# A change to a kernel

A Trainium2 kernel in raw Bass. Each change is traced through the code before it is run; then its result is given, and at the end why.

## The inputs

From the reference program:

~~~python
kernel_name = 'mk_audio_tower_d1_tok_audfeat512_r4_e2ca60'
~~~

The reference program's inputs, by name, type and shape:

~~~text
x: float32 [32, 750, 32]
L0_tok_W: float32 [128, 512]
L0_tok_b: float32 [128]
L0_attn_init_states: float32 [4, 64]
L0_attn_A: float32 [64, 64]
L0_attn_B: float32 [128, 256]
L0_attn_C: float32 [256, 128]
L0_attn_D: float32 [128, 128]
L0_ffn_gate_w: float32 [8, 128]
L0_ffn_biases: float32 [8]
L0_ffn_w1: float32 [8, 128, 256]
L0_ffn_w3: float32 [8, 128, 256]
L0_ffn_w2: float32 [8, 256, 128]
L0_ffn_sw1: float32 [128, 256]
L0_ffn_sw3: float32 [128, 256]
L0_ffn_sw2: float32 [256, 128]
~~~

## The kernel

This version passes the check below. Parts that the changes do not touch are left out, as marked.

~~~python
import math
from contextlib import ExitStack
import concourse.bass as bass
from concourse import mybir
F32 = mybir.dt.float32
BF16 = mybir.dt.bfloat16
I32 = mybir.dt.int32
U32 = mybir.dt.uint32
ALU = mybir.AluOpType
ACT = mybir.ActivationFunctionType
AX_X = mybir.AxisListType.X
P = 128
RING = 4
class Tile:
    def __init__(self, rnd, j, ring=RING):
        self.index = j if isinstance(rnd, int) else rnd * ring + j
        self.slot = j % ring
        self.turn = rnd + j // ring
        self.static = isinstance(rnd, int)
def wait_for(eng, sem, count):
    if isinstance(count, int) and count <= 0:
        return
    eng.wait_ge(sem, count)
def audio_tower_kernel(nc, x, tok_w, tok_b, init_states, a_mat, b_mat, c_mat, d_mat, gate_w, gate_b,
                       w1, w3, w2, sw1, sw3, sw2, out):
    B, T, F = x.shape
    D, PF = tok_w.shape
    HEADS, DH = init_states.shape
    E, _, HID = w1.shape
    STRIDE = PF // F // 2
    CH = STRIDE * F
    L = (T - 2 * STRIDE) // STRIDE + 1
    STEPS = P // B
    TILES = L // STEPS
    NH = CH // P
    NPAIR = HEADS * DH // P
    REGION = 1 << (TILES * P + 2 * P - 1).bit_length()
    RTILES = REGION // P
    RW = P + 4
    XR = 16
    WORD = 8
    NT = 2 * TILES + E - 1
    TOKENS = TILES * P
    PAD_RADIX = 1 << (TOKENS).bit_length()
    COLS = -(-(NT + 2) // WORD) * WORD
    LATE_BANKS = 2
    PER_BANK = 4
    EARLY = TILES - LATE_BANKS * PER_BANK
    EARLY_SPANS = [(n * EARLY // 5, (n + 1) * EARLY // 5) for n in range(5)]
    LATE_SPANS = [(EARLY + n * PER_BANK, EARLY + (n + 1) * PER_BANK) for n in range(LATE_BANKS)]
    SPANS = EARLY_SPANS[:3] + LATE_SPANS[:1] + EARLY_SPANS[3:4] + LATE_SPANS[1:] + EARLY_SPANS[4:]
    assert D == P and B * STEPS == P and TILES * STEPS == L and CH == NH * P and NPAIR * P == HEADS * DH
    E2 = math.exp(2.0)
    EPS = 1e-5
    with ExitStack() as ctx:
        def sb(name, shape, dt=F32):
            return ctx.enter_context(nc.sbuf_tensor(name, shape, dt))
        def ps(name, shape, dt=F32):
            return ctx.enter_context(nc.psum_tensor(name, shape, dt))
        def sem(name):
            return ctx.enter_context(nc.semaphore(name))
        ident = sb("ident", [P, P])
# ... lines 63 to 85 left out
        XT = sb("XT", [P, RING, NPAIR, P])
# ... lines 87 to 127 left out
        t_exp = sb("t_exp", [1, COLS])
        t_first = sb("t_first", [1, COLS])
        t_valid = sb("t_valid", [1, COLS])
        t_row = sb("t_row", [1, COLS])
        e_pair = sb("e_pair", [1, COLS // 2])
        e_four = sb("e_four", [1, COLS // 4])
        row_words = sb("row_words", [1, COLS // 2 - 1], I32)
        expert_words = sb("expert_words", [1, COLS // 8], I32)
        sig = sb("sig", [P, TILES, 2])
        sig_sum = sb("sig_sum", [P, TILES])
        sig_inv = sb("sig_inv", [P, TILES])
        prob = sb("prob", [P, TILES, 2])
        sw13 = sb("sw13", [P, 2, HID])
        sw2_sb = sb("sw2_sb", [P, 2, D])
        w_all = sb("w_all", [P, E, 2 * HID + 2 * D])
        xg = sb("xg", [P, XR, RW])
        xgT = sb("xgT", [P, 4, P])
        w_now = sb("w_now", [P, 3, 2 * HID + 2 * D])
        act_h = sb("act_h", [P, 2, 2 * P])
        hid = sb("hid", [P, 2, 2, P])
        yo = sb("yo", [P, XR, D])
        weigh = xT[:, :, :].rearrange("p q n -> p (q n)")[:, 0:2 * (TILES - EARLY) * P].rearrange("p (k j n) -> p k j n", j=2, n=P)
        yin = xin[:, 0:L, :].rearrange("p (k j c) f -> p k j (c f)", k=TILES, j=2)
        rows_bank = ps("rows_bank", [P, 512])
        tok_ps = ps("tok_ps", [P, 512])
        uT_ps = ps("uT_ps", [P, 512])
        V_ps = ps("V_ps", [P, NPAIR, 256])
        xtok_ps = ps("xtok_ps", [P, 512])
        xsT_ps = ps("xsT_ps", [P, NPAIR, 256])
        y_ps = ps("y_ps", [P, 512])
        n_ps = ps("n_ps", [P, 512])
        up_ps = (tok_ps, y_ps)
        down_ps = (uT_ps, n_ps)
        rows_ps = (xtok_ps, rows_bank)
        hidT_ps = (V_ps[:, :, :].rearrange("p a b -> p (a b)"), xsT_ps[:, :, :].rearrange("p a b -> p (a b)"))
        shared_ring = (tok_ps, hidT_ps[0], hidT_ps[1], y_ps)
        late_ps = (tok_ps, y_ps)
        shared_down_ps = rows_ps
        V = V_ps[:, :, 0:P]
        XSP = xsT_ps[:, :, 0:P]
        routed = nc.dram_tensor("routed", [E * REGION + P, RW], F32, kind="Internal").ap()
        results = nc.dram_tensor("results", [2 * TOKENS, D], F32, kind="Internal").ap()
        names = ("waits_passed w_loaded w_turned tok_b_loaded small_loaded late_loaded table_warm consts_made ad_zeroed ident_zeroed ident_made x0_loaded gate_loaded "
                 "set_done set_copied set_vec "
                 "tok_done uT_done even_done odd_done xtok_done xsT_done y_done nT_done gate_done rank_done "
                 "xT_ready uT_copied even_copied odd_copied xsT_copied nT_copied std1_ready std2_ready "
                 "h_ready stats1_ready mom1_ready inv1_ready u_ready rowmax_ready rowinv_ready xs_ready "
                 "h2_ready stats2_ready mom2_ready inv2_ready xn_ready shift2_ready "
                 "biased_ready scores_read top_ready topi_ready pick_ready oh_ready "
                 "ranked_ready rank_read pickrank_ready slots_ready out_stored "
                 "ffn_loaded spare_padded pads_ready padded tables_made table_ready sig_ready prob_ready "
                 "sup_done sact_ready shid_ready sout_done sadded up_done act_ready hid_ready w_placed out_done yo_ready "
                 "xgT_done xgT_copied mid_ready fin_ready weigh_ready mixed late_fin").split()
        S = type("S", (), {n: sem(n) for n in names})
        sent_back = [sem(f"sent_back{i}") for i in range(XR)]
        xg_loaded = [sem(f"xg_loaded{i}") for i in range(XR)]
        yin_loaded = {span: sem(f"yin_loaded{span[0]}") for span in SPANS}
        X_GROUPS = [(0, 5), (5, 9), (9, 13), (13, 17)] + [(n, min(n + 16, L + 1)) for n in range(17, L + 1, 16)]
        x_loaded = [sem(f"x_loaded{i}") for i in range(len(X_GROUPS))]
        scattered = [sem(f"scattered{i}") for i in range(RING)]
        by_quarter = x[:, 0:(L + 1) * STRIDE, :].rearrange("b (n g s) f -> g b n (s f)", g=STEPS, s=NH)
        CONSTS = 16
        ROW_RADIX = RTILES * E
        TOWER_LOOP = (RING, 2, 5, 2)
        block = ctx.enter_context(nc.Block())
        def run_steps(eng, step, last, loop=TOWER_LOOP, start=0):
            ring, first, end, shift = loop
            for s in range(start, first * ring + shift):
                step(0, s)
            with eng.Fori(first, end) as rnd:
                for s in range(shift, shift + ring):
                    step(rnd, s)
            for s in range(end * ring + shift, last + 1):
                step(0, s)
        def unrolled_steps(step, first, last):
            for s in range(first, last + 1):
                step(0, s)
        def wait_alone(eng, sem, count):
            wait_for(eng, sem, count)
            if not isinstance(count, int):
                eng.sem_inc(S.waits_passed, 1)
        def tile(rnd, s, lag, tiles=TILES, ring=RING):
            if isinstance(rnd, int) and not 0 <= s - lag < tiles:
                return None
            return Tile(rnd, s - lag, ring)
        def shared_up_bank(k):
            return shared_ring[k % 4] if k < EARLY else hidT_ps[k % 2]
        def load_word(eng, w):
            return eng.value_load(expert_words[0:1, w:w + 1], min_val=0, max_val=E ** WORD - 1)
        def expert(k, in_words):
            return in_words[(k + 2) // WORD] // E ** ((k + 2) % WORD) % E
        by_step = out.rearrange("b (k c) d -> c b k d", c=STEPS)
        def store_steps(eng, k0, k1, steps):
            for c in steps:
                eng.dma_start(by_step[c, :, k0:k1, :], h2_all[c * B:(c + 1) * B, k0:k1, :]).then_inc(S.out_stored, 16)
        def store_results(eng, steps):
            def store_early(span):
                eng.wait_ge(S.fin_ready, span[1])
                store_steps(eng, *span, steps)
            def store_late(n):
                eng.wait_ge(S.late_fin, n + 1)
                store_steps(eng, *LATE_SPANS[n], steps)
            for span in EARLY_SPANS[:4]:
                store_early(span)
            store_late(0)
            store_early(EARLY_SPANS[4])
            store_late(1)
        @block.sync
        def _(sp):
            def load(group):
                n0, n1 = X_GROUPS[group]
                for g in range(STEPS):
                    sp.dma_start(xin[g * B:(g + 1) * B, n0:n1, :], by_quarter[g, :, n0:n1, :]).then_inc(x_loaded[group], 16)
            load(0)
            sp.dma_start(tok_b_bc[:], tok_b.unsqueeze(0).to_broadcast([P, D])).then_inc(S.tok_b_loaded, 16)
            load(1)
            sp.dma_start(x0[:], init_states.rearrange("h d -> (h d)").rearrange("(q p) -> p q", p=P), allow_slow_non_contiguous=True).then_inc(S.x0_loaded, 16)
            load(2)
            load(3)
            sp.dma_start(c_sb[:, :, :], c_mat.rearrange("(q p) d -> p q d", p=P)).then_inc(S.late_loaded, 16)
            sp.dma_start(d_sb[:], d_mat).then_inc(S.late_loaded, 16)
            for group in range(4, len(X_GROUPS)):
                load(group)
            sp.dma_start(sw13[:, 0, :], sw1).then_inc(S.ffn_loaded, 16)
            sp.dma_start(sw13[:, 1, :], sw3).then_inc(S.ffn_loaded, 16)
            sp.dma_start(sw2_sb[:, :, :], sw2.rearrange("(q p) d -> p q d", p=P)).then_inc(S.ffn_loaded, 16)
            sp.dma_start(w_all[:, :, 0:HID], w1.rearrange("e p h -> p e h")).then_inc(S.ffn_loaded, 16)
            sp.dma_start(w_all[:, :, HID:2 * HID], w3.rearrange("e p h -> p e h")).then_inc(S.ffn_loaded, 16)
            for q in range(2):
                sp.dma_start(w_all[:, :, 2 * HID + q * D:2 * HID + (q + 1) * D], w2[:, q * P:(q + 1) * P, :].rearrange("e p d -> p e d")).then_inc(S.ffn_loaded, 16)
            sp.wait_ge(S.consts_made, CONSTS)
            sp.dma_start(routed[E * REGION - P:E * REGION, :], pad_row[:]).then_inc(S.spare_padded, 16)
# ... lines 260 to 266 left out
            sp.wait_ge(S.table_ready, 2)
            sp.wait_ge(S.ffn_loaded, 16 * 7)
            for r in range(RING):
                sp.wait_ge(scattered[r], 32 * len(range(r, TILES, RING)))
            sp.wait_ge(S.padded, 16 * E)
            sp.wait_ge(S.spare_padded, 16)
            for k in range(NT):
# ... lines 274 to 277 left out
                if k >= XR:
                    sp.wait_ge(sent_back[t.slot], t.turn * 16)
                    sp.wait_ge(S.xgT_done, k - XR + 1)
                sp.dma_start(xg[:, t.slot, :], routed[bass.ds(picked[k % 2] * P, P), :]).then_inc(xg_loaded[t.slot], 16)
            for r in range(XR):
                sp.wait_ge(sent_back[r], 16 * len(range(r, NT, XR)))
            by_tile = results.rearrange("(k p j) d -> p k j d", p=P, j=2)
            for k0, k1 in SPANS:
                sp.dma_start(yin[:, k0:k1, :, :], by_tile[:, k0:k1, :, :]).then_inc(yin_loaded[k0, k1], 16)
            store_results(sp, range(0, STEPS // 2))
            sp.wait_ge(S.out_stored, 16 * STEPS * len(SPANS))
        @block.gpsimd
        def _(pool):
            pool.memset(ad[:], 0.0).then_inc(S.ad_zeroed, 1)
            pool.memset(ident[:], 0.0).then_inc(S.ident_zeroed, 1)
            pool.wait_ge(S.ident_zeroed, 1)
            pool.affine_select(out=ident[:], in_=ident[:], compare_op=ALU.not_equal, fill=1.0, base=0,
                               pattern=[[-1, P]], channel_multiplier=1).then_inc(S.ident_made, 1)
            pool.memset(tri[:], 1.0).then_inc(S.consts_made, 1)
            pool.memset(ones[:], 1.0).then_inc(S.consts_made, 1)
            pool.iota(iota8[:], [[1, E]], base=0, channel_multiplier=0, allow_small_or_imprecise_dtypes=True).then_inc(S.consts_made, 1)
            pool.iota(base[:], [[REGION, E]], base=0, channel_multiplier=0, allow_small_or_imprecise_dtypes=True).then_inc(S.consts_made, 1)
            pool.memset(uT[:, 0, 0:B], 0.0).then_inc(S.consts_made, 1)
            pool.memset(XT[:, RING - 1, :, :], 0.0).then_inc(S.consts_made, 1)
            pool.iota(tag_all[:, :, :], [[2 * P, TILES], [1, 2]], base=0, channel_multiplier=2).then_inc(S.consts_made, 1)
            pool.iota(tile_no[:], [[1, COLS]], base=-2, channel_multiplier=0, allow_small_or_imprecise_dtypes=True).then_inc(S.consts_made, 1)
            pool.iota(region_at[:], [[REGION, E]], base=0, channel_multiplier=0, allow_small_or_imprecise_dtypes=True).then_inc(S.consts_made, 1)
            pool.memset(upto[:, :, :], 1.0).then_inc(S.consts_made, 1)
            pool.memset(pad_row[:], 0.0).then_inc(S.consts_made, 1)
# ... lines 307 to 320 left out
            for k in range(NT):
                pool.wait_ge(S.yo_ready, k + 1)
                pool.indirect_dma_start(out=results, out_offset=bass.IndirectOffsetOnAxis(ap=xg[:, k % XR, D:D + 1].bitcast(I32), axis=0),
                                        in_=yo[:, k % XR, :], in_offset=None, bounds_check=2 * TOKENS - 1,
                                        oob_is_err=False).then_inc(sent_back[k % XR], 16)
        @block.tensor
        def _(pe):
            pe.wait_ge(S.ident_made, 1)
            pe.wait_ge(S.w_turned, 2)
            for q in range(2 * NH):
                ins = pe.transpose(tok_ps[:, q * P:(q + 1) * P], w_turned[:, q * P:(q + 1) * P], ident[:])
            ins.then_inc(S.set_done, 1)
            def turn_small():
                pe.wait_ge(S.small_loaded, 16 * 3)
                pe.transpose(y_ps[:, 0:P], ad[:], ident[:])
                for q in range(NPAIR):
                    ins = pe.transpose(y_ps[:, (1 + q) * P:(2 + q) * P], b_sb[:, q, :], ident[:])
                ins.then_inc(S.set_done, 1)
            def square():
                pe.wait_ge(S.set_copied, 3)
                pe.matmul(y_ps[:, 0:P], adT[:], ad[:], start=True, stop=True)
                for q in range(NPAIR):
                    ins = pe.matmul(y_ps[:, (1 + q) * P:(2 + q) * P], bT[:, q, :], ad[:], start=True, stop=True)
                ins.then_inc(S.set_done, 1)
            def turn_gate():
                pe.wait_ge(S.gate_loaded, 16 * 2)
                pe.transpose(rows_bank[:, 0:E], gate_raw[:], ident[0:E, 0:E]).then_inc(S.set_done, 1)
            def logits(t):
                if t:
                    wait_for(pe, S.nT_copied, t.index + 1)
                    if t.index == 0:
                        pe.wait_ge(S.set_copied, 5)
                    pe.matmul(n_ps[:, 2 * P:2 * P + E], nT_all[:, t.index, :], gateT[:], start=True, stop=True).then_inc(S.gate_done, 1)
            def odd_part(t):
                if t:
                    wait_for(pe, S.even_copied, t.index + 1)
                    pe.matmul(V[:, :, P // 2:P], a2d[:], XT[:, t.slot, :, 0:P // 2], start=False, stop=True,
                              skip_group_check=True).then_inc(S.odd_done, 1)
            def project(t):
                if t:
                    wait_for(pe, S.xsT_copied, t.index + 1)
                    wait_for(pe, S.h2_ready, t.index)
                    if t.static and t.index == 0:
                        pe.wait_ge(S.late_loaded, 16 * 2)
                    for q in range(NPAIR):
                        pe.matmul(y_ps[:, 0:D], xsT[:, q, :], c_sb[:, q, :], start=q == 0, stop=False)
                    pe.matmul(y_ps[:, 0:D], uT[:, t.slot, B:B + P], d_sb[:], start=False, stop=True).then_inc(S.y_done, 1)
            def step(rnd, s):
                if t := tile(rnd, s, 5):
                    wait_for(pe, S.xs_ready, t.index + 1)
                    wait_for(pe, S.xsT_copied, t.index)
                    for q in range(NPAIR):
                        ins = pe.transpose(XSP[:, q, :], xs[:, q * P:(q + 1) * P], ident[:])
                    ins.then_inc(S.xsT_done, 1)
                if t := tile(rnd, s, 4):
                    wait_for(pe, S.odd_copied, t.index + 1)
                    wait_for(pe, S.xs_ready, t.index)
                    for q in range(NPAIR):
                        ins = pe.transpose(xtok_ps[:, q * P:(q + 1) * P], XT[:, t.slot, q, :], ident[:])
                    ins.then_inc(S.xtok_done, 1)
                if t := tile(rnd, s, 3):
                    wait_for(pe, S.uT_copied, t.index + 1)
                    wait_for(pe, S.odd_copied, t.index)
                    if t.static and t.index == 0:
                        pe.wait_ge(S.set_copied, 4)
                    for q in range(NPAIR):
                        pe.matmul(V[:, q, :], b_sb[:, q, :], uT[:, t.slot, B:B + P], start=q == 0, stop=False, skip_group_check=True)
                    for q in range(NPAIR):
                        pe.matmul(V[:, q, :], ba[:, q, :], uT[:, t.slot, 0:P], start=False, stop=False, skip_group_check=True)
                    prev = (t.slot - 1) % RING
                    if t.static and t.index == 0:
                        pe.wait_ge(S.set_vec, 1)
                        pe.matmul(V[:, :, 0:B], ad[:], XT[:, prev, :, P - B:P], start=False, stop=False, skip_group_check=True)
                    pe.matmul(V[:, :, 0:P // 2], a2d[:], XT[:, prev, :, P // 2:P], start=False, stop=False,
                              skip_group_check=True).then_inc(S.even_done, 1)
                if t := tile(rnd, s, 7):
                    wait_for(pe, S.xn_ready, t.index + 1)
                    wait_for(pe, S.scores_read, t.index)
                    pe.transpose(n_ps[:, 0:P], send[:, t.index, 0, 0:D], ident[:]).then_inc(S.nT_done, 1)
                if t := tile(rnd, s, 8):
                    wait_for(pe, S.oh_ready, t.index + 1)
                    wait_for(pe, S.uT_copied, min(t.index + 6, TILES) if t.static else t.index + 6)
                    pe.matmul(uT_ps[:, P:P + E], tri[:], oh[:], start=True, stop=True)
                    pe.matmul(uT_ps[:, P + E:P + 2 * E], ones[:], oh[:], start=True, stop=True).then_inc(S.rank_done, 1)
                if t := tile(rnd, s, 1):
                    wait_for(pe, S.xT_ready, t.index + 1)
                    wait_for(pe, S.h_ready, t.index)
                    if t.static and t.index == 0:
                        pe.wait_ge(S.set_copied, 1)
                    for q in range(2 * NH):
                        off = t.index * P + (q // NH) * B
                        ins = pe.matmul(tok_ps[:, 0:D], xT[:, q % NH, off:off + P], wT[:, q, :], start=q == 0, stop=q == 2 * NH - 1)
                    ins.then_inc(S.tok_done, 1)
                if s >= TILES + 2:
                    odd_part(tile(rnd, s, 3))
                    project(tile(rnd, s, 5))
                    logits(tile(rnd, s, 7))
                    return
                logits(tile(rnd, s, 7))
                odd_part(tile(rnd, s, 3))
                if t := tile(rnd, s, 2):
                    wait_for(pe, S.u_ready, t.index + 1)
                    wait_for(pe, S.rank_read, t.index - 5)
                    pe.transpose(uT_ps[:, 0:P], u[:, t.slot, :], ident[:]).then_inc(S.uT_done, 1)
                project(tile(rnd, s, 5))
            turn_small()
# ... lines 427 to 431 left out
            unrolled_steps(step, 2, TILES + 2)
            pe.wait_ge(S.ffn_loaded, 16 * 7)
            def up(ps_bank, weights, xT_ap):
                for w in range(2):
                    for q in range(2):
                        at = (2 * w + q) * P
                        ins = pe.matmul(ps_bank[:, at:at + P], weights[:, w, q * P:(q + 1) * P], xT_ap, start=True, stop=True)
                return ins
            def shared_up(k):
                ahead = 4 if k < EARLY else 2
                wait_for(pe, S.shid_ready, k - ahead + 1)
                up(shared_up_bank(k), sw13, nT_all[:, k, :]).then_inc(S.sup_done, 1)
            def shared_down(k):
                pe.wait_ge(S.shid_ready, k + 1)
                pe.wait_ge(S.sadded, max(k - 1, 0))
                for q in range(2):
                    ins = pe.matmul(shared_down_ps[k % 2][:, 0:D], hid[:, k % 2, q, :], sw2_sb[:, q, :], start=q == 0, stop=q == 1)
                ins.then_inc(S.sout_done, 1)
            def shared(first, end, begun=0):
                for k in range(first, end):
                    if k >= first + begun:
                        shared_up(k)
                    if k > first:
                        shared_down(k - 1)
                shared_down(end - 1)
            pe.wait_ge(S.h_ready, TILES)
            shared_up(0)
            step(0, TILES + 3)
            pe.wait_ge(S.odd_copied, TILES)
            shared_up(1)
            step(0, TILES + 4)
            pe.wait_ge(S.xsT_copied, TILES)
            shared_up(2)
            step(0, TILES + 5)
            pe.wait_ge(S.h2_ready, TILES)
            shared_up(3)
            step(0, TILES + 6)
            step(0, TILES + 7)
            pe.wait_ge(S.xs_ready, TILES)
            for k in range(EARLY):
                if 4 <= k + 3 < EARLY:
                    shared_up(k + 3)
                shared_down(k)
            pe.wait_ge(S.sadded, EARLY)
            for sm in (S.h_ready, S.h2_ready, S.scores_read, S.rank_read):
                pe.wait_ge(sm, TILES)
            def transpose_rows(t):
                wait_for(pe, xg_loaded[t.slot], (t.turn + 1) * 16)
                wait_for(pe, S.xgT_copied, t.index - 1)
                pe.transpose(rows_ps[t.slot % 2][:, 0:P], xg[:, t.slot, 0:D], ident[:]).then_inc(S.xgT_done, 1)
            def step(s):
                if t := tile(0, s, 0, NT, XR):
                    wait_for(pe, S.xgT_copied, t.index + 1)
                    wait_for(pe, S.w_placed, t.index + 1)
                    wait_for(pe, S.hid_ready, t.index - 1)
                    for q in range(4):
                        ins = pe.matmul(up_ps[t.index % 2][:, q * P:(q + 1) * P], w_now[:, t.index % 3, q * P:(q + 1) * P],
                                        xgT[:, t.index % 4, :], start=True, stop=True)
                    ins.then_inc(S.up_done, 1)
                if t := tile(0, s, -2, NT, XR):
                    transpose_rows(t)
                if t := tile(0, s, 1, NT, XR):
                    wait_for(pe, S.hid_ready, t.index + 1)
                    wait_for(pe, S.yo_ready, t.index - 1)
                    for q in range(2):
                        ins = pe.matmul(down_ps[t.index % 2][:, 0:D], hid[:, t.index % 2, q, :], w_now[:, t.index % 3, 2 * HID + q * D:2 * HID + (q + 1) * D],
                                        start=q == 0, stop=q == 1)
                    ins.then_inc(S.out_done, 1)
            pe.wait_ge(S.table_ready, 2)
            transpose_rows(Tile(0, 0, XR))
            transpose_rows(Tile(0, 1, XR))
            for s in range(NT + 1):
                step(s)
            pe.wait_ge(S.hid_ready, NT)
            def late_down(k):
                pe.wait_ge(S.shid_ready, k + 1)
                n, at = (k - EARLY) // PER_BANK, (k - EARLY) % PER_BANK * P
                for q in range(2):
                    ins = pe.matmul(late_ps[n][:, at:at + D], hid[:, k % 2, q, :], sw2_sb[:, q, :],
                                    start=at == 0 and q == 0, stop=False, skip_group_check=True)
                ins.then_inc(S.sout_done, 1)
            for k in range(EARLY, TILES):
                shared_up(k)
                if k > EARLY:
                    late_down(k - 1)
            late_down(TILES - 1)
            pe.wait_ge(S.weigh_ready, 2 * (TILES - EARLY))
            for n, span in enumerate(LATE_SPANS):
                pe.wait_ge(yin_loaded[span], 16)
                for k in range(*span):
                    at = (k - EARLY) % PER_BANK * P
                    for j in range(2):
                        ins = pe.matmul(late_ps[n][:, at:at + D], weigh[:, k - EARLY, j, :], yin[:, k, j, :],
                                        start=False, stop=j == 1, skip_group_check=True)
                ins.then_inc(S.mixed, 1)
        @block.scalar
        def _(act):
            def copy(o, i, scale=1.0):
                return act.activation(o, i, ACT.Copy, scale=scale)
            act.dma_start(w_raw[:], tok_w).then_inc(S.w_loaded, 16)
            act.wait_ge(S.ad_zeroed, 1)
            for hp in range(2):
                act.dma_start(ad[hp * DH:(hp + 1) * DH, hp * DH:(hp + 1) * DH], a_mat).then_inc(S.small_loaded, 16)
            act.dma_start(b_sb[:, :, :], b_mat.rearrange("d (q m) -> d q m", q=NPAIR)).then_inc(S.small_loaded, 16)
            act.wait_ge(S.consts_made, 3)
            act.activation(warm[:], iota8[:, 0:1], ACT.Sqrt, bias=EPS).then_inc(S.table_warm, 1)
            act.wait_ge(S.set_done, 1)
            copy(wT[:, :, :], tok_ps[:, :].rearrange("p (q d) -> p q d", q=2 * NH)).then_inc(S.set_copied, 1)
            act.dma_start(gate_raw[:], gate_w).then_inc(S.gate_loaded, 16)
            act.dma_start(gate_b_bc[:], gate_b.unsqueeze(0).to_broadcast([P, E])).then_inc(S.gate_loaded, 16)
            def copy_even(t):
                if t:
                    wait_for(act, S.even_done, t.index + 1)
                    copy(XT[:, t.slot, :, 0:P // 2], V[:, :, 0:P // 2]).then_inc(S.even_copied, 1)
            def copy_normed(t):
                if t:
                    wait_for(act, S.nT_done, t.index + 1)
                    copy(nT_all[:, t.index, :], n_ps[:, 0:P]).then_inc(S.nT_copied, 1)
            def step(rnd, s):
                if t := tile(rnd, s, 5):
                    wait_for(act, S.xsT_done, t.index + 1)
                    copy(xsT[:, :, :], XSP, scale=E2).then_inc(S.xsT_copied, 1)
                if s >= TILES + 2:
                    copy_even(tile(rnd, s, 3))
                    copy_normed(tile(rnd, s, 7))
                if t := tile(rnd, s, 2):
                    wait_for(act, S.mom1_ready, t.index + 1)
                    act.activation(std1[:], mom1[:, 1:2], ACT.Sqrt, bias=EPS).then_inc(S.std1_ready, 1)
                if t := tile(rnd, s, 6):
                    wait_for(act, S.mom2_ready, t.index + 1)
                    act.activation(std2[:], mom2[:, 1:2], ACT.Sqrt, bias=EPS).then_inc(S.std2_ready, 1)
                if s < TILES + 2:
                    copy_even(tile(rnd, s, 3))
                    copy_normed(tile(rnd, s, 7))
                if t := tile(rnd, s, 3):
                    wait_for(act, S.odd_done, t.index + 1)
                    copy(XT[:, t.slot, :, P // 2:P], V[:, :, P // 2:P]).then_inc(S.odd_copied, 1)
                if t := tile(rnd, s, 2):
                    wait_for(act, S.uT_done, t.index + 1)
                    copy(uT[:, t.slot, B:B + P], uT_ps[:, 0:P])
                    copy(uT[:, (t.slot + 1) % RING, 0:B], uT_ps[:, P - B:P]).then_inc(S.uT_copied, 1)
                if t := tile(rnd, s, 6):
                    wait_for(act, S.shift2_ready, t.index + 1)
                    h2 = h2_all[:, t.index, :].unsqueeze(1).to_broadcast([P, 2, D])
                    act.activation(send[:, t.index, :, 0:D], h2, ACT.Identity, bias=shift2[:], scale=inv2[:]).then_inc(S.xn_ready, 1)
            step(0, 0)
            step(0, 1)
            act.wait_ge(S.set_done, 2)
            copy(adT[:], y_ps[:, 0:P]).then_inc(S.set_copied, 1)
            copy(bT[:, :, :], y_ps[:, P:3 * P].rearrange("p (q d) -> p q d", q=NPAIR)).then_inc(S.set_copied, 1)
            act.wait_ge(S.set_done, 3)
            copy(a2d[:], y_ps[:, 0:P])
            copy(ba[:, :, :], y_ps[:, P:3 * P].rearrange("p (q d) -> p q d", q=NPAIR)).then_inc(S.set_copied, 1)
            act.wait_ge(S.set_done, 4)
            copy(gateT[:], rows_bank[:, 0:E]).then_inc(S.set_copied, 1)
            unrolled_steps(step, 2, TILES + 6)
            act.activation(warm[:], iota8[:, 0:1], ACT.Silu)
            def shared_silu(k):
                act.wait_ge(S.sup_done, k + 1)
                act.wait_ge(S.shid_ready, max(k - 1, 0))
                act.activation(act_h[:, k % 2, :], shared_up_bank(k)[:, 0:2 * P], ACT.Silu).then_inc(S.sact_ready, 1)
            for k in range(4):
                shared_silu(k)
            act.wait_ge(S.scores_read, TILES)
            act.activation(sig[:, :, :], top_s[:, :, 0:2], ACT.Sigmoid).then_inc(S.sig_ready, 1)
            for k in range(4, EARLY):
                shared_silu(k)
            def copy_rows(t):
                wait_for(act, S.xgT_done, t.index + 1)
                copy(xgT[:, t.index % 4, :], rows_ps[t.slot % 2][:, 0:P]).then_inc(S.xgT_copied, 1)
            def step(s):
                if t := tile(0, s, 0, NT, XR):
                    wait_for(act, S.up_done, t.index + 1)
                    wait_for(act, S.hid_ready, t.index - 1)
                    act.activation(act_h[:, t.index % 2, :], up_ps[t.index % 2][:, 0:2 * P], ACT.Silu).then_inc(S.act_ready, 1)
                if t := tile(0, s, -2, NT, XR):
                    copy_rows(t)
                if t := tile(0, s, 1, NT, XR):
                    wait_for(act, S.out_done, t.index + 1)
                    if t.index >= XR:
                        act.wait_ge(sent_back[t.slot], t.turn * 16)
                    copy(yo[:, t.slot, :], down_ps[t.index % 2][:, 0:D]).then_inc(S.yo_ready, 1)
                if 0 <= s - WORD < 2 * (TILES - EARLY):
                    k, j = divmod(s - WORD, 2)
                    act.wait_ge(S.prob_ready, 1)
                    act.activation(weigh[:, k, j, :], ident[:], ACT.Identity, scale=prob[:, EARLY + k, j:j + 1]).then_inc(S.weigh_ready, 1)
            copy_rows(Tile(0, 0, XR))
            copy_rows(Tile(0, 1, XR))
            for s in range(NT + 1):
                step(s)
            act.wait_ge(S.hid_ready, NT)
            for k in range(EARLY, TILES):
                shared_silu(k)
            store_results(act, range(STEPS // 2, STEPS))
        @block.vector
        def _(dve):
            dve.wait_ge(S.w_loaded, 16)
            for h in range(2):
                dve.tensor_copy(w_turned[:, h * CH:(h + 1) * CH].rearrange("d (s g f) -> d s g f", s=NH, g=STEPS),
                                w_raw[:, h * CH:(h + 1) * CH].rearrange("d (g s f) -> d s g f", s=NH, g=STEPS)).then_inc(S.w_turned, 1)
            dve.wait_ge(S.consts_made, CONSTS)
            def gate_hidden(turn, bank, done):
                dve.tensor_tensor(hid[:, turn, :, :].rearrange("p q n -> p (q n)"), act_h[:, turn, :],
                                  bank[:, 2 * P:4 * P], ALU.mult).then_inc(done, 1)
            def shared_gate(k):
                dve.wait_ge(S.sact_ready, k + 1)
                dve.wait_ge(S.sout_done, max(k - 1, 0))
                gate_hidden(k % 2, shared_up_bank(k), S.shid_ready)
            def shared_add(k):
                dve.wait_ge(S.sout_done, k + 1)
                dve.tensor_tensor(h2_all[:, k, :], shared_down_ps[k % 2][:, 0:D], h2_all[:, k, :], ALU.add).then_inc(S.sadded, 1)
            def early(k):
                shared_gate(k)
                if k > 0:
                    shared_add(k - 1)
            def step(rnd, s):
                ln1, ln2, srt, cho, mx = (tile(rnd, s, lag) for lag in (2, 6, 8, 7, 4))
                if t := ln1:
# ... lines 650 to 678 left out
                if t := mx:
                    wait_for(dve, S.xtok_done, t.index + 1)
                    xh = xtok_ps[:, 0:NPAIR * P].rearrange("p (h d) -> p h d", h=HEADS)
                    dve.tensor_reduce(rowmax[:], xh, AX_X, ALU.max, apply_absolute_value=True).then_inc(S.rowmax_ready, 1)
                if t := ln1:
                    wait_for(dve, S.std1_ready, t.index + 1)
# ... lines 685 to 691 left out
                if t := ln1:
                    wait_for(dve, S.inv1_ready, t.index + 1)
                    dve.tensor_scalar(u[:, t.slot, :], h1, mom1[:, 0:1], inv1[:, 0:1], ALU.subtract, ALU.mult).then_inc(S.u_ready, 1)
                if t := ln2:
                    wait_for(dve, S.inv2_ready, t.index + 1)
# ... lines 697 to 736 left out
            for q in range(NPAIR):
                ins = dve.tensor_copy(XT[:, RING - 1, q, P - B:P], x0[:, q:q + 1].to_broadcast([P, B]))
            ins.then_inc(S.set_vec, 1)
            dve.wait_ge(S.gate_loaded, 16 * 2)
            unrolled_steps(step, 3, TILES + 7)
            made = 0
            def link(ins):
                nonlocal made
                made += 1
                ins.then_inc(S.tables_made, 1)
                dve.wait_ge(S.tables_made, made)
            def over(ap, n):
                return ap.unsqueeze(1).to_broadcast([1, n, E])
            def pack(o, i, radix, first=0):
                pairs = i[:, first:first + 2 * o.shape[1]].rearrange("a (n two) -> a n two", two=2)
                return dve.scalar_tensor_tensor(out=o[:], in0=pairs[:, :, 1], scalar=float(radix), in1=pairs[:, :, 0], op0=ALU.mult, op1=ALU.add)
# ... lines 753 to 758 left out
            link(dve.tensor_copy(ntile[:], cnt_s[:]))
            early(2)
            link(dve.tensor_tensor(ends_m[:, :, :], upto[:, :, :], over(ntile[:], E), ALU.mult))
            link(dve.tensor_reduce(ends[:], ends_m[:, :, :], AX_X, ALU.add))
            link(dve.tensor_tensor(past[:, :, :], tile_no[:].unsqueeze(2).to_broadcast([1, COLS, E]), over(ends[:], COLS), ALU.is_ge))
            early(3)
            link(dve.tensor_reduce(t_exp[:], past[:, :, :], AX_X, ALU.add))
            early(4)
            link(dve.tensor_tensor(past_n[:, :, :], past[:, :, :], over(ntile[:], COLS), ALU.mult))
            early(5)
            link(dve.tensor_reduce(t_first[:], past_n[:, :, :], AX_X, ALU.add))
            early(6)
            link(dve.scalar_tensor_tensor(out=t_row[:], in0=tile_no[:], scalar=1.0, in1=t_first[:], op0=ALU.add, op1=ALU.subtract))
            link(dve.tensor_scalar(t_valid[:], t_exp[:], float(E), None, ALU.is_lt))
            link(dve.tensor_tensor(t_row[:], t_row[:], t_valid[:], ALU.mult))
            early(7)
            link(dve.scalar_tensor_tensor(out=t_row[:], in0=t_exp[:], scalar=float(RTILES), in1=t_row[:], op0=ALU.mult, op1=ALU.add))
            link(dve.tensor_scalar(t_row[:], t_row[:], -1.0, None, ALU.add))
            link(dve.tensor_scalar(t_exp[:], t_exp[:], float(E - 1), None, ALU.min))
            pack(row_words, t_row, ROW_RADIX, first=2).then_inc(S.table_ready, 1)
            early(8)
            link(pack(e_pair, t_exp, E))
            link(pack(e_four, e_pair, E ** 2))
            pack(expert_words, e_four, E ** 4).then_inc(S.table_ready, 1)
            dve.wait_ge(S.sig_ready, 1)
            link(dve.tensor_tensor(sig_sum[:], sig[:, :, 0], sig[:, :, 1], ALU.add))
            link(dve.reciprocal(sig_inv[:], sig_sum[:]))
            dve.tensor_tensor(prob[:, :, :], sig[:, :, :], sig_inv[:].unsqueeze(2).to_broadcast([P, TILES, 2]), ALU.mult).then_inc(S.prob_ready, 1)
            early(9)
            dve.wait_ge(S.table_ready, 2)
            words = []
            for k in range(10, EARLY):
                early(k)
                if len(words) < COLS // WORD:
                    words.append(load_word(dve, len(words)))
            shared_add(EARLY - 1)
            def place_weights(k):
                wait_for(dve, S.out_done, k - 2)
                dve.tensor_copy(w_now[:, k % 3, :], w_all[:, bass.ds(expert(k, words), 1), :].rearrange("p a h -> p (a h)")).then_inc(S.w_placed, 1)
            dve.wait_ge(S.ffn_loaded, 16 * 7)
            place_weights(0)
            place_weights(1)
            for k in range(NT):
                dve.wait_ge(S.act_ready, k + 1)
                wait_for(dve, S.out_done, k - 1)
                gate_hidden(k % 2, up_ps[k % 2], S.hid_ready)
                if k + 2 < NT:
                    place_weights(k + 2)
                if k % WORD == 4 and len(words) < COLS // WORD:
                    words.append(load_word(dve, len(words)))
            def combine(k0, k1):
                dve.wait_ge(S.sadded, k1)
                for k in range(k0, k1):
                    dve.scalar_tensor_tensor(out=h2_all[:, k, :], in0=yin[:, k, 0, :], scalar=prob[:, k, 0:1], in1=h2_all[:, k, :],
                                             op0=ALU.mult, op1=ALU.add).then_inc(S.mid_ready, 1)
                for k in range(k0, k1):
                    dve.wait_ge(S.mid_ready, k + 1)
                    dve.scalar_tensor_tensor(out=h2_all[:, k, :], in0=yin[:, k, 1, :], scalar=prob[:, k, 1:2], in1=h2_all[:, k, :],
                                             op0=ALU.mult, op1=ALU.add).then_inc(S.fin_ready, 1)
            dve.wait_ge(S.prob_ready, 1)
            dve.wait_ge(S.out_done, NT)
            for k in range(EARLY, TILES):
                shared_gate(k)
                if k >= TILES - 3:
                    lead = 2 * (k - TILES + 3)
                    for span in EARLY_SPANS[lead // 3:(lead + 1) // 3 + 1]:
                        dve.wait_ge(yin_loaded[span], 16)
                    combine(lead, lead + 2)
            def add_late(n):
                dve.wait_ge(S.mixed, n + 1)
                h2 = h2_all[:, LATE_SPANS[n][0]:LATE_SPANS[n][1], :]
                dve.tensor_tensor(h2, late_ps[n][:, :].rearrange("p (k d) -> p k d", d=D), h2, ALU.add).then_inc(S.late_fin, 1)
            def combine_span(span):
                dve.wait_ge(yin_loaded[span], 16)
                combine(*span)
# ... lines 834 to 839 left out
_INS = ["x", "L0_tok_W", "L0_tok_b", "L0_attn_init_states", "L0_attn_A", "L0_attn_B", "L0_attn_C", "L0_attn_D",
        "L0_ffn_gate_w", "L0_ffn_biases", "L0_ffn_w1", "L0_ffn_w3", "L0_ffn_w2", "L0_ffn_sw1", "L0_ffn_sw3", "L0_ffn_sw2"]
_OUT = ((32, 92, 128), "float32")
def kernel(**inputs):
# ... lines 844 to 849 left out
    for name in _INS:
        a = _np.ascontiguousarray(inputs[name])
        arrays[f"in_{name}_dram"] = a
        args.append(nc.dram_tensor(f"in_{name}_dram", a.shape, _mybir.dt.from_np(a.dtype), kind="ExternalInput").ap())
    shape, dtype = _OUT
    args.append(nc.dram_tensor("out_dram", shape, _mybir.dt.from_np(_np.dtype(dtype)), kind="ExternalOutput").ap())
# ... lines 856 to 859 left out
~~~

## The check

Each version is built for the chip and then run in the instruction-level simulator with its race detector on. The run must end, and the outputs must be finite and agree with the reference within bounds. A version can fail by a data race, a semaphore race, a deadlock, NaN or inf, wrong values, a read of memory that it has not written, or a refusal by the build. The simulator fills memory that was never written with NaN and refuses most reads of bytes that still belong to an earlier tile.

## Change 1, to the kernel above

~~~diff
--- before.py
+++ after.py
@@ -159,6 +159,8 @@
         up_ps = (tok_ps, y_ps)
         down_ps = (uT_ps, n_ps)
         rows_ps = (xtok_ps, rows_bank)
+        def rows_of(t):
+            return (down_ps if t.index < 2 else rows_ps)[t.slot % 2]
         hidT_ps = (V_ps[:, :, :].rearrange("p a b -> p (a b)"), xsT_ps[:, :, :].rearrange("p a b -> p (a b)"))
         shared_ring = (tok_ps, hidT_ps[0], hidT_ps[1], y_ps)
         late_ps = (tok_ps, y_ps)
@@ -468,40 +470,55 @@
             step(0, TILES + 6)
             step(0, TILES + 7)
             pe.wait_ge(S.xs_ready, TILES)
-            for k in range(EARLY):
+            def transpose_rows(t):
+                wait_for(pe, xg_loaded[t.slot], (t.turn + 1) * 16)
+                wait_for(pe, S.xgT_copied, t.index - 1)
+                pe.transpose(rows_of(t)[:, 0:P], xg[:, t.slot, 0:D], ident[:]).then_inc(S.xgT_done, 1)
+            def expert_up(t):
+                wait_for(pe, S.xgT_copied, t.index + 1)
+                wait_for(pe, S.w_placed, t.index + 1)
+                wait_for(pe, S.hid_ready, t.index - 1)
+                for q in range(4):
+                    ins = pe.matmul(up_ps[t.index % 2][:, q * P:(q + 1) * P], w_now[:, t.index % 3, q * P:(q + 1) * P],
+                                    xgT[:, t.index % 4, :], start=True, stop=True)
+                ins.then_inc(S.up_done, 1)
+            def expert_down(t):
+                wait_for(pe, S.hid_ready, t.index + 1)
+                wait_for(pe, S.yo_ready, t.index - 1)
+                for q in range(2):
+                    ins = pe.matmul(down_ps[t.index % 2][:, 0:D], hid[:, t.index % 2, q, :], w_now[:, t.index % 3, 2 * HID + q * D:2 * HID + (q + 1) * D],
+                                    start=q == 0, stop=q == 1)
+                ins.then_inc(S.out_done, 1)
+            def step(s):
+                if t := tile(0, s, 0, NT, XR):
+                    expert_up(t)
+                if t := tile(0, s, -2, NT, XR):
+                    transpose_rows(t)
+                if t := tile(0, s, 1, NT, XR):
+                    expert_down(t)
+            for k in range(EARLY - 3):
                 if 4 <= k + 3 < EARLY:
                     shared_up(k + 3)
                 shared_down(k)
-            pe.wait_ge(S.sadded, EARLY)
             for sm in (S.h_ready, S.h2_ready, S.scores_read, S.rank_read):
                 pe.wait_ge(sm, TILES)
-            def transpose_rows(t):
-                wait_for(pe, xg_loaded[t.slot], (t.turn + 1) * 16)
-                wait_for(pe, S.xgT_copied, t.index - 1)
-                pe.transpose(rows_ps[t.slot % 2][:, 0:P], xg[:, t.slot, 0:D], ident[:]).then_inc(S.xgT_done, 1)
-            def step(s):
-                if t := tile(0, s, 0, NT, XR):
-                    wait_for(pe, S.xgT_copied, t.index + 1)
-                    wait_for(pe, S.w_placed, t.index + 1)
-                    wait_for(pe, S.hid_ready, t.index - 1)
-                    for q in range(4):
-                        ins = pe.matmul(up_ps[t.index % 2][:, q * P:(q + 1) * P], w_now[:, t.index % 3, q * P:(q + 1) * P],
-                                        xgT[:, t.index % 4, :], start=True, stop=True)
-                    ins.then_inc(S.up_done, 1)
-                if t := tile(0, s, -2, NT, XR):
-                    transpose_rows(t)
-                if t := tile(0, s, 1, NT, XR):
-                    wait_for(pe, S.hid_ready, t.index + 1)
-                    wait_for(pe, S.yo_ready, t.index - 1)
-                    for q in range(2):
-                        ins = pe.matmul(down_ps[t.index % 2][:, 0:D], hid[:, t.index % 2, q, :], w_now[:, t.index % 3, 2 * HID + q * D:2 * HID + (q + 1) * D],
-                                        start=q == 0, stop=q == 1)
-                    ins.then_inc(S.out_done, 1)
             pe.wait_ge(S.table_ready, 2)
             transpose_rows(Tile(0, 0, XR))
             transpose_rows(Tile(0, 1, XR))
-            for s in range(NT + 1):
+            shared_down(EARLY - 3)
+            pe.wait_ge(S.shid_ready, EARLY - 1)
+            expert_up(Tile(0, 0, XR))
+            shared_down(EARLY - 2)
+            shared_down(EARLY - 1)
+            expert_up(Tile(0, 1, XR))
+            pe.wait_ge(S.sadded, EARLY)
+            transpose_rows(Tile(0, 2, XR))
+            transpose_rows(Tile(0, 3, XR))
+            expert_down(Tile(0, 0, XR))
+            for s in range(2, NT):
                 step(s)
+            shared_up(EARLY)
+            step(NT)
             pe.wait_ge(S.hid_ready, NT)
             def late_down(k):
                 pe.wait_ge(S.shid_ready, k + 1)
@@ -510,10 +527,9 @@
                     ins = pe.matmul(late_ps[n][:, at:at + D], hid[:, k % 2, q, :], sw2_sb[:, q, :],
                                     start=at == 0 and q == 0, stop=False, skip_group_check=True)
                 ins.then_inc(S.sout_done, 1)
-            for k in range(EARLY, TILES):
+            for k in range(EARLY + 1, TILES):
                 shared_up(k)
-                if k > EARLY:
-                    late_down(k - 1)
+                late_down(k - 1)
             late_down(TILES - 1)
             pe.wait_ge(S.weigh_ready, 2 * (TILES - EARLY))
             for n, span in enumerate(LATE_SPANS):
@@ -594,11 +610,11 @@
                 shared_silu(k)
             act.wait_ge(S.scores_read, TILES)
             act.activation(sig[:, :, :], top_s[:, :, 0:2], ACT.Sigmoid).then_inc(S.sig_ready, 1)
-            for k in range(4, EARLY):
+            for k in range(4, EARLY - 1):
                 shared_silu(k)
             def copy_rows(t):
                 wait_for(act, S.xgT_done, t.index + 1)
-                copy(xgT[:, t.index % 4, :], rows_ps[t.slot % 2][:, 0:P]).then_inc(S.xgT_copied, 1)
+                copy(xgT[:, t.index % 4, :], rows_of(t)[:, 0:P]).then_inc(S.xgT_copied, 1)
             def step(s):
                 if t := tile(0, s, 0, NT, XR):
                     wait_for(act, S.up_done, t.index + 1)
@@ -617,10 +633,14 @@
                     act.activation(weigh[:, k, j, :], ident[:], ACT.Identity, scale=prob[:, EARLY + k, j:j + 1]).then_inc(S.weigh_ready, 1)
             copy_rows(Tile(0, 0, XR))
             copy_rows(Tile(0, 1, XR))
-            for s in range(NT + 1):
+            shared_silu(EARLY - 1)
+            act.wait_ge(S.shid_ready, EARLY)
+            for s in range(NT):
                 step(s)
             act.wait_ge(S.hid_ready, NT)
-            for k in range(EARLY, TILES):
+            shared_silu(EARLY)
+            step(NT)
+            for k in range(EARLY + 1, TILES):
                 shared_silu(k)
             store_results(act, range(STEPS // 2, STEPS))
         @block.vector
@@ -786,25 +806,24 @@
             dve.tensor_tensor(prob[:, :, :], sig[:, :, :], sig_inv[:].unsqueeze(2).to_broadcast([P, TILES, 2]), ALU.mult).then_inc(S.prob_ready, 1)
             early(9)
             dve.wait_ge(S.table_ready, 2)
+            dve.wait_ge(S.ffn_loaded, 16 * 7)
             words = []
-            for k in range(10, EARLY):
-                early(k)
-                if len(words) < COLS // WORD:
-                    words.append(load_word(dve, len(words)))
-            shared_add(EARLY - 1)
             def place_weights(k):
                 wait_for(dve, S.out_done, k - 2)
                 dve.tensor_copy(w_now[:, k % 3, :], w_all[:, bass.ds(expert(k, words), 1), :].rearrange("p a h -> p (a h)")).then_inc(S.w_placed, 1)
-            dve.wait_ge(S.ffn_loaded, 16 * 7)
-            place_weights(0)
-            place_weights(1)
+            words.append(load_word(dve, 0))
+            for k in range(10, EARLY):
+                early(k)
+                if k >= EARLY - 2:
+                    place_weights(k - EARLY + 2)
+            shared_add(EARLY - 1)
             for k in range(NT):
                 dve.wait_ge(S.act_ready, k + 1)
                 wait_for(dve, S.out_done, k - 1)
                 gate_hidden(k % 2, up_ps[k % 2], S.hid_ready)
                 if k + 2 < NT:
                     place_weights(k + 2)
-                if k % WORD == 4 and len(words) < COLS // WORD:
+                if k % WORD == 2 and len(words) < COLS // WORD:
                     words.append(load_word(dve, len(words)))
             def combine(k0, k1):
                 dve.wait_ge(S.sadded, k1)
~~~

### Trace

1. The diff, hunk by hunk.
 - `rows_of(t)`: tiles 0 and 1 use `down_ps` = (uT_ps, n_ps); later tiles keep `rows_ps` = (xtok_ps, rows_bank).
 - Tensor: the shared loop shrinks to `range(EARLY - 3)`; `sadded` wait moves; expert helpers move up; steps 0 and 1 are written out; `shared_up(EARLY)` goes before `step(NT)`.
 - Tensor tail: late loop starts at EARLY+1.
 - Scalar: `shared_silu(EARLY-1)` follows two `copy_rows`; new wait `shid_ready >= EARLY`; `copy_rows` reads `rows_of`; `shared_silu(EARLY)` precedes `step(NT)`.
 - Vector: `ffn_loaded` wait and word 0 move up; `place_weights(0/1)` move inside the shared loop; later words load at k%8==2.

2. Constants. B=32, L=92, STEPS=4, TILES=23, EARLY=15. E is 8 if `E ** WORD` words are to be exact in fp32, so NT=46+7=53, COLS=56, 7 expert words. XR=16. No new tensor is allocated.

3. Are uT_ps and n_ps free at the first transposes? Before them PE waits `h_ready, h2_ready, scores_read, rank_read` for 23 and `table_ready` 2. uT_ps has readers ACT (`uT_copied`, waited to 23 in the lag-8 step) and DVE (`rank_read` 23). n_ps has readers ACT (`nT_copied`, waited to 23 by `logits`) and DVE (`scores_read` 23). The table arithmetic partly sits in unprinted lines (partly left out: kernel, step 3), but it precedes `table_ready`. Both banks are free.

4. Which shared matmuls are issued before the transposes? k=1..11 issue shared_up(4..14), and k=0..11 issue shared_down(0..11). `shared_down(11)` needs shid_ready 12 and sadded 10. Scalar silus 4..13 run before `copy_rows(0)`, so gates up to 13 do not need the transposes. The transposes need xg loads, which the sync queue issues after table_ready, the scatters and pads; none of these needs a later DVE step.

5. First overlap, expert_up(0). It writes up_ps[0]=tok_ps. The shared ring put k=12 in tok_ps (12%4=0), 13 in hidT[0], 14 in hidT[1], 11 in y_ps. PE waits `shid_ready >= 14`: gates 0..13 complete, and gate 12 itself followed silu 12. tok_ps is free. expert_up(1) writes y_ps; gate 11 is covered by the same count.

6. Is there a cycle around w_placed 1?
 - DVE early(13): sact 14 (silu 13, before copy_rows), sout 12, gate gives shid 14; shared_add(12) needs sout 13.
 - PE shared_down(12) needs shid 13 and sadded 11; it comes after the transposes and before expert_up(0), so sout reaches 13.
 - DVE place_weights(0) gives w_placed 1. PE expert_up(0) then runs with xgT_copied 1.
 - DVE early(14): gate 14 needs sact 15; Scalar issues silu 14 after both row copies, with sup_done 15 and shid 13. sout 13 holds. Then shared_add(13) needs sout 14.
 - PE shared_down(13) follows expert_up(0): shid 14, sadded 12, both met. shared_down(14): shid 15, sadded 13 (add 12 in early(13)), met.
 - DVE place_weights(1) gives w_placed 2; expert_up(1) goes. shared_add(14) needs sout 15, then PE's wait `sadded` 15 passes.
 Every wait has a producer ahead of it.

7. Scalar side: after silu 14 it waits shid 15, produced by gate 14 which needs only silu 14 and sout 13. step(0) waits up_done 1 and overwrites act_h[0], last read by gate 14; the new wait covers it. act_h[1] was read by gate 13. `copy_rows(2)` waits xgT_done 3, which PE reaches after sadded 15. step(1) needs up_done 2, xgT_done 4, out_done 1; expert_down(0) needs hid_ready 1 from DVE k=0. No cycle.

8. Row banks 2 and 3. Transpose 2 writes xtok_ps, last written by shared_down(14) and read by add 14; transpose 3 writes rows_bank, read by add 13. `sadded` 15 orders both. Expert_down(0) writes uT_ps over row tile 0: `xgT_copied >= 1` was awaited in expert_up(0). Expert_down(1) in step(2) writes n_ps over row tile 1: `xgT_copied >= 2` came with expert_up(1). Both start with start=True. The order of tiles matches Scalar's, and both sides call `rows_of`.

9. hid and w_now. Expert gate k=0 writes hid[0] with no out_done wait (count -1). Its last reader is shared_down(14), and DVE passed sout 15 in shared_add(14). k=1 writes hid[1], reader shared_down(13), covered. place_weights(0), (1), (2) fill slots 0, 1, 2 for the first time; place_weights(3) waits out_done 1. w_all is loaded: `ffn_loaded` 112 precedes, seven DMAs counted.

10. Do words arrive before use? Trip k places tile k+2, whose word is (k+4)//8. Word 1 is first needed at k=4, loaded at k=2; word 2 at 12, loaded at 10; word 6 at 44, loaded at 42. The last, k+2=52, uses 54//8=6. At k=50 len is 7 and none is added. place 0 and 1 use word 0, loaded after DVE's own `table_ready` 2 wait.

11. Middle trip, s=20: up(20) has hid_ready 19 and w_placed 21; transpose 22 has xgT_copied 21 and bank xtok_ps, free of tile 20; down(20-1) has yo_ready 18. xgT slot 22%4=2 was used by up(18), and Scalar has up_done 21 first. Unchanged pattern.

12. Tail. PE step(52): up(52), down(51) with yo_ready 50. shared_up(15) writes hidT[1] (xsT_ps), last read by gate 14; its own wait is only shid 14, but shared_down(14) on this queue awaited shid 15. sup_done reaches 16. step(53): down(52) with hid 53 and yo 51; Scalar's step(51) gives yo 51. Scalar after step(52) waits hid 53, so act_h[1] (expert 51) is free; silu 15 needs sup 16, issued without waiting for yo 53. Then yo(52) waits out_done 53. DVE's loop needs out_done 51 at k=52 and then waits 53 before gate 15 rewrites hid[1]. These waits close.

13. Late loop: k=16..22 issue shared_up(k), late_down(k-1), then late_down(22): the same sequence as before, with 15 already issued. late_down(15) writes tok_ps after hid_ready 53, so experts 51 and 52 have left up_ps. yin loads depend on sent_back, hence yo 53, reached in step 12.

14. Names: tower `step(0, TILES + 7)` is called before `def step(s)`; `transpose_rows` and the helpers are defined before use. Operands keep their shapes and engines.

15. Weighing: no fault appears. The riskiest access is expert_up(0) on tok_ps amid shared work, closed by `pe.wait_ge(S.shid_ready, EARLY - 1)`; next is the reuse of act_h[0], closed by `act.wait_ge(S.shid_ready, EARLY)`. The forecast is that the check should be passed.

Verdict before the run: it passes the check (chance of passing: 92 in 100).

### Result

The version passed the check.

## Why change 1 passed

A near version failed with a data race:

~~~text
RaceCondition: Single-core race (core 0)
WRITE(act_h) without proper synchronization with prior op READ(act_h) which is DVE instruction #609, but this WRITE is only synchronized with DVE instructions through #608.
Prior Instruction I-5546 : DVE TensorTensor wait:S[sout_done]>=13 out=[dt.float32@hid_set:[[512, 128], [1, 256]]] in=[dt.float32@act_h_set:[[512, 128], [1, 256]], dt.float32@xsT_ps_set+256:[[512, 128], [1, 256]]] op=AluOpType.mult  update:S[shid_ready]++1
Current Instruction I-3838 : ACT Activation wait:S[up_done]>=1 out=[dt.float32@act_h_set:[[512, 128], [1, 256]]] in=[dt.float32@tok_ps_set:[[512, 128], [1, 256]], 0, 1, 0] func=ActivationFunctionType.Silu  update:S[act_ready]++1
~~~

From that version to this one:

~~~diff
--- before.py
+++ after.py
@@ -635,4 +635,5 @@
             copy_rows(Tile(0, 1, XR))
             shared_silu(EARLY - 1)
+            act.wait_ge(S.shid_ready, EARLY)
             for s in range(NT):
                 step(s)
~~~

The easiest place to break is `act_h[0]` where Scalar passes from shared to expert work. `shared_silu(EARLY - 1)` is k=14 and fills `act_h[0]`. DVE gate 14 reads it, and expert 0's Silu in `step(0)` overwrites it.

That Silu waits only `up_done` 1; its `hid_ready` count is -1 and emits nothing. `up_done` 1 rests on `expert_up(0)`, which waited `shid_ready` 14 and `w_placed` 1. Both are met once DVE has finished `place_weights(0)`, which stands directly before gate 14.

The near version's message fits: the write is synchronized with DVE through #608, by the code's order likely the `place_weights(0)` copy, while the read is #609. I-5546 waits `sout_done` 13 and takes `xsT_ps`, which is gate 14 (14%4=2, `hidT_ps[1]`). I-3838 reads `tok_ps` after `up_done` 1, which is expert 0's Silu.

`act.wait_ge(S.shid_ready, EARLY)` asks for 15, the increment of gate 14 itself, so its read is complete before the overwrite. The deciding rule comes from the code and the message: a reader on another engine must be known complete before the overwrite, here by its own completion count. The Trainium skill's architecture overview likewise says the engines run in parallel and synchronize only through semaphores.

On a chip. No chip run of this version is shown, and a pass in the simulator leaves that open.

The trace in hindsight. The forecast was right. Step 7 decided it: it named gate 14 as last reader of `act_h[0]` and the wait for `shid_ready` 15 as its cover, exactly the pair of the near version's message. Recounted: 15 early tiles, 53 expert tiles, 7 words; gate 14 waits `sout_done` 13; word 6 loads at k=42 and is first used at k=44; `step(NT)` needs `hid_ready` 53 and `yo_ready` 51. Step 2 used E=8, which the input shapes give, and step 3 touched unprinted table lines. The pass settles, for the simulator, the doubts about a deadlock in step 6 and about the reused banks in steps 3, 5, 8 and 12.

To carry over. When a new phase on one engine starts before the old phase has drained elsewhere, check each double buffer both phases share: the first write of the new phase, whose usual count is zero or negative, needs a wait for the old phase's last reader, not for the instruction before it.
